# A change to a kernel

A Trainium2 kernel in raw Bass. Each change is traced through the code before it is run; then its result is given, and at the end why.

## The inputs

The reference program's inputs, by name, type and shape:

~~~text
x: float32 [4, 512, 512]
ctx_2048: float32 [4, 512, 512]
mask_BxS2_bk0: bool [4, 512]
L0_attn_in_proj_w: float32 [2320, 512]
L0_attn_out_proj_w: float32 [512, 1024]
L0_attn_D: float32 [16]
L0_attn_dt_bias: float32 [16]
L0_attn_A_log: float32 [16]
L0_attn_bnorm_w: float32 [128]
L0_attn_cnorm_w: float32 [128]
L0_attn_ln_w: float32 [512]
L0_attn_ln_b: float32 [512]
L0_ffn_W_r: float32 [512, 1]
L0_ffn_b_r: float32 [1]
L0_ffn_W1: float32 [512, 2048]
L0_ffn_b1: float32 [2048]
L0_ffn_W2: float32 [2048, 512]
L0_ffn_b2: float32 [512]
L0_ffn_position_ids: int32 [4, 1024]
L0_ffn_cache_position: int32 [1024]
L1_attn_weight_qkv: float32 [768, 512]
L1_attn_weight_proj: float32 [512, 512]
L1_ffn_w1: float32 [1408, 512]
L1_ffn_w2: float32 [512, 1408]
L1_ffn_w3: float32 [1408, 512]
~~~

## The kernel

This version passes the check below. Parts that the changes do not touch are left out, as marked.

~~~python
from contextlib import ExitStack
import numpy as np
import concourse.bass as bass
from concourse import mybir
F32 = mybir.dt.float32
F32R = mybir.dt.float32r
BF16 = mybir.dt.bfloat16
F8 = mybir.dt.float8e4
U32 = mybir.dt.uint32
U8 = mybir.dt.uint8
U16 = mybir.dt.uint16
ALU = mybir.AluOpType
# ... lines 13 to 16 left out
BATCH, SEQ, D = 4, 512, 512
NT = BATCH * SEQ // P
TPB = SEQ // P
# ... lines 20 to 25 left out
FIRST_TURNS, LAST_TURN = 3, NT - 1
# ... lines 27 to 35 left out
ASCALE = float(AHD) ** -0.5
HID = 1408
KH = HID // P
ABS, QUARTERS = 8, 4
MAGIC = 1.5 * 2.0 ** 23
FP8_MAX = 448.0
HANDED_ON = {"squared": ("bc_squared", NT), "d_mean": ("bc_turned", NT), "e_mean": ("bcT_ready", NT),
             "f_mean": ("pair_done", NT), "e_centred": ("cb_ready", NT), "e_back": ("xs_ready", 2 * NT), "f_centred": ("sums_done", NT),
             "f_scale": ("ex_ready", NT), "f_rounded": ("y_skip", NT), "h_scale": ("x_scaled", NT),
             "oT_lo": ("z_ready", 2 * NT), "wproj_hi": ("yT_hi", 2 * NT), "wproj_lo": ("yT_lo", 2 * NT),
             "h_rounded": ("out_done", NT), "h_gain": ("bc_scaled", NT), "v_ready": ("y_done", 2 * NT),
             "q_step": ("y_gated", 2 * NT), "v_mean": ("y_added", 2 * NT),
             "tops_made": ("z_tanh", 2 * NT), "limits_made": ("dt_log", 3 * NT), "limits_turned": ("bc_rms", 2 * NT),
             "scale_step": ("cum_done", NT), "weighed": ("cum_kept", NT), "picked": ("neg_cum", NT),
             "pT_lo": ("decay_exp", 4 * NT), "ctx_lo": ("w_ready", 4 * NT), "early_h": ("xs_weighted", 3 * BATCH),
             "e_scales": ("un_split", NT - FIRST_TURNS), "at_step": ("y_split", 2 * LAST_TURN),
             "qkv_done": ("un_out", 16 * (NT - FIRST_TURNS)), "qkv_ready": ("un_back", 16 * (NT - FIRST_TURNS)),
             "crossed": ("y_out", 32 * LAST_TURN), "h_done": ("y_back_0", 16 * LAST_TURN),
             "o_turned": ("y_back_1", 16 * LAST_TURN)}
def behind(n, lags):
    return [n - lag if 0 <= n - lag < NT else None for lag in range(lags)]
class Waits:
    def __init__(self, engine, sig):
        self.engine, self.sig, self.seen = engine, sig, {}
    def wait_ge(self, name, count):
        if self.seen.get(name, 0) < count:
            self.engine.wait_ge(self.sig(name), count + HANDED_ON.get(name, (name, 0))[1])
            self.seen[name] = count
class Steps:
    def __init__(self):
        self.n = 0
    def next(self):
        self.n += 1
        return self.n
class Banks:
    def __init__(self, banks, held):
# ... lines 72 to 80 left out
        long, after = self.held[key[0]]
# ... lines 82 to 103 left out
def decoder_kernel(nc, x_in, ctx_in, ctxT_in, mask_in, win_in, wout_in, d_in, dtb_in, alog_in, bw_in, cw_in,
                   lnw_in, lnb_in, wr_in, br_in, w1_in, b1_in, w2_in, b2_in, wqkv_in, wproj_in,
                   f1_in, f2_in, f3_in, out):
    with ExitStack() as top:
        signals = {}
        def sig(name):
            name = HANDED_ON.get(name, (name, 0))[0]
            if name not in signals:
                signals[name] = top.enter_context(nc.semaphore(name))
            return signals[name]
        banks = Banks([top.enter_context(nc.psum_tensor(f"bank{i}", [P, 512], F32)) for i in range(8)], {
            "un": (0.5, 4.5), "proj0": (1.5, 7), "proj_x": (2.8, 2), "proj_z": (2.8, 3), "bcT": (0.3, 2.5),
            "sums": (0.6, 2), "cum": (0.3, 2), "pair": (0.3, 2), "off": (0.9, 3), "y": (1.8, 3), "state": (0.9, 3),
            "yT": (0.5, 7.5), "out": (5.5, 2), "u": (0.5, 2.5), "scores": (3.5, 3), "p": (0.5, 3), "read": (2.6, 3),
# ... lines 118 to 141 left out
        un_planes = Region(nc, lo_start, ph.at).ring("un_planes", 2, [P, 2, D], U16)
# ... lines 143 to 147 left out
        un_rows = nc.dram_tensor("un_rows", (NT, P, 2, D), U16)
        y_rows = nc.dram_tensor("y_rows", (NT, 2, P, 2, 512), U16)
# ... lines 150 to 181 left out
        def y_planes(k, n):
            return planes_in(zs[k % 2][:, n * 512:(n + 1) * 512])
        def turned_halves(ap):
            return ap.bitcast(U16).rearrange("p (k r) -> p k r", r=2 * P)
        def turned_y(k, n):
            return banks.of["yT", k, n][:] if k == LAST_TURN else y[k % 2][:, n * 512:(n + 1) * 512]
# ... lines 188 to 242 left out
        before = ph.one("before", [P, P])
# ... lines 244 to 335 left out
        for n in range(NT):
# ... lines 337 to 341 left out
            o_whole.append((("o_begun", n + 1), ("o_added", ADDS[n] + 1), ("o_added", ADDS[n] + 2), last)[s])
            pv_added += [("o_added", ADDS[n] + 1), ("o_added", ADDS[n] + 2), last][:s]
# ... lines 344 to 350 left out
        def tensor_program(e):
# ... lines 352 to 372 left out
            def project(i, n):
# ... lines 374 to 382 left out
                product(bank[:, 0:b - a], [pair for k in range(KD) for pair in thrice(
                    hi[:, k, :], lo[:, k, :], win_hi[:, k, a:b], win_lo[:, k, a:b])]).then_inc(sig("projected"), 1)
            def turn_bc(m):
                bank = banks.claim(w, ("bcT", m), "bcT_ready", m + 1)
                w.wait_ge("bc_scaled", m + 1)
                for n in range(2):
                    made = e.transpose(bank[:, n * P:(n + 1) * P], bc_half(m, n)[:], ident[:])
                made.then_inc(sig("bc_turned"), 1)
            def sums(m):
                bank = banks.claim(w, ("sums", m), "ex_ready", m + 1)
                w.wait_ge("consts", 8)
                w.wait_ge("dt_step", 4 * m + 4)
                logs = dt[m % 2][:, 2, :]
                for n in sums_of(m):
                    made = e.matmul(bank[:, n * NH:(n + 1) * NH], (upto, beyond)[n][:], logs, start=True, stop=True)
                made.then_inc(sig("sums_done"), 1)
# ... lines 399 to 403 left out
            def pair(m):
                bank = banks.claim(w, ("pair", m), "cb_ready", m + 1)
                if m == 1:
                    keep_busy(bank, 8)
                w.wait_ge("bcT_ready", m + 1)
                e.matmul(bank[:, 0:P], cb[:], cT[:], start=True, stop=True).then_inc(sig("pair_done"), 1)
            def off_product(m, n):
                if m % TPB == 0:
                    return
                oi, _ = order_of(m)
                bank = banks.claim(w, ("off", m, n), "off_scaled", 2 * oi + n + 1)
                w.wait_ge("bcT_ready", m + 1)
                w.wait_ge("state_ready", 2 * oi + 2)
                e.matmul(bank[:], cT[:], state[:, n * 512:(n + 1) * 512], start=True, stop=True).then_inc(
                    sig("off_done"), 1)
            def y_product(m, n):
                bank = banks.claim(w, ("y", m, n), "y_added", 2 * m + n + 1)
                w.wait_ge("xs_ready", 2 * m + 2)
                for j in range(NH // 2):
                    h = n * NH // 2 + j
                    w.wait_ge("w_ready", NG * m + h // HG + 1)
                    made = e.matmul(bank[:, j * HD:(j + 1) * HD], wgt[h // HG][:, h % HG, :],
                                    xs[m % 2][:, h * HD:(h + 1) * HD], start=True, stop=True)
                made.then_inc(sig("y_done"), 1)
            def state_product(m):
                if m % TPB == TPB - 1:
                    return
                _, si = order_of(m)
                for n in range(2):
                    bank = banks.claim(w, ("state", m, n), "state_ready", 2 * si + n + 1)
                    w.wait_ge("xs_weighted", si + 1)
                    e.matmul(bank[:], bs[m % 2][:], xs[m % 2][:, n * 512:(n + 1) * 512],
                             start=True, stop=True).then_inc(sig("state_done"), 1)
            def turn_y(k, n):
                bank = banks.claim(w, ("yT", k, n), "yT_lo", 2 * k + n + 1)
                w.wait_ge("y_gated", 2 * k + n + 1)
                turn(bank, y[k % 2][:, n * 512:(n + 1) * 512], 4, ident).then_inc(sig("y_turned"), 1)
            def mix_out(k):
# ... lines 442 to 444 left out
                product(bank[:], [pair for c in range(DI // P) for pair in thrice(
                    yT_hi[:, c * P:(c + 1) * P], yT_lo[:, c * P:(c + 1) * P], wout_hi[:, c, :],
                    wout_lo[:, c, :])]).then_inc(sig("out_done"), 1)
            def turn_u(i):
                bank = banks.claim(w, ("u", i), "uT_hi", NT + i + 1)
                w.wait_ge("u_ready", NT + i + 1)
                turn(bank, b_u[i % 2], KD, ident).then_inc(sig("u_turned"), 1)
            def scores(i):
                b = i // TPB
                bank = banks.claim(w, ("scores", i), "masked", i + 1)
                w.wait_ge("uT_hi", NT + i + 1)
                w.wait_ge(f"ctxT_loaded_{b}", 16)
                uT = b_uT[i % 2]
                product(bank[:], [(uT[:, k * P:(k + 1) * P], wq[:, b, k, :]) for k in range(KD)]).then_inc(
                    sig("scored"), 1)
            turn_un(0)
            project(0, 0)
            project(0, 1)
            project(0, 2)
            project(0, 3)
            running(0)
            sums(0)
            turn_un(1)
            project(0, 4)
# ... lines 469 to 514 stand in the diff
                bank = banks.claim(w, ("p", i), "pT_lo", i + 1)
                w.wait_ge("exped", i + 1)
                turn(bank, sc[i % 3], TPB, ident).then_inc(sig("p_turned"), 1)
            def recall(i):
                b = i // TPB
                bank = banks.claim(w, ("read", i), "x_recalled", i + 1)
                if i in (6, 10, 14):
                    keep_busy(bank, 6)
                w.wait_ge("pT_lo", i + 1)
                for k in range(TPB):
                    w.wait_ge("ctx_lo", 2 * b + k // 2 + 1)
                    cols = slice(k * P, (k + 1) * P)
                    made = product(bank[:], thrice(pT_hi[i % 2][:, cols], pT_lo[:, cols], ctx_hi[:, k, :],
# ... lines 528 to 616 left out
            scores(1)
            turn_p(0)
            turn_limits(0)
            scores(2)
            spread_tops(0)
            turn_p(1)
            for n in range(3, NT + 7):
# ... lines 624 to 631 left out
                if t1 is not None and t1 > 2:
                    scores(t1)
# ... lines 634 to 643 left out
                if t0 is not None:
                    turn_u(t0)
# ... lines 646 to 711 left out
            def turn_o(n):
                bank = banks.claim(w, ("o", n), "oT_lo", n + 1)
                w.wait_ge(*o_whole[n])
                turn(bank, o[n % 2], KD, ident).then_inc(sig("o_turned"), 1)
# ... lines 716 to 732 left out
            def e_product(n):
# ... lines 734 to 737 left out
                product(bank[:], [(eT[:, k * P:(k + 1) * P], wq[:, i // TPB, k, :]) for k in range(KD)]).then_inc(
                    sig("crossed"), 1)
# ... lines 740 to 744 left out
            def turn_last_h(p):
# ... lines 746 to 748 left out
                turn(bank, f_h[(NT - 1) % 2][:, a:b], (b - a) // P, ident).then_inc(sig("o_turned"), 1)
            def f_up(n):
                for p, (a, b) in enumerate(parts):
# ... lines 752 to 757 left out
                    product(bank[:, 0:b - a], [(fqT[n % 6][:, k * P:(k + 1) * P], f3[:, k, a:b]) for k in range(KD)]
                            ).then_inc(sig("h_done"), 1)
# ... lines 760 to 800 left out
        def vector_program(e):
            w, own = Waits(e, sig), Steps()
            def a_stats(g):
# ... lines 804 to 815 left out
            def normal(i):
                b, c = divmod(i, TPB)
                w.wait_ge("stat_step", stats_by(group_of(i)))
                if i:
                    w.wait_ge("uT_lo", i)
                e.tensor_scalar(un[:], x[i][:], a_mv[b % 2][:, c, 0:1], a_rs[b % 2][:, 2, c:c + 1],
                                ALU.subtract, ALU.mult).then_inc(sig("u_ready"), 1)
            def scale_un(i):
                bank = un if i >= FIRST_TURNS else banks.of["un", i]
                w.wait_ge("ln_loaded", 32)
                if i >= FIRST_TURNS:
                    w.wait_ge("un_back", 16 * (i - FIRST_TURNS + 1))
# ... lines 828 to 833 left out
            def low_uT(i):
                w.wait_ge("uT_hi", i + 1)
                e.tensor_tensor(a_uT_lo[i % 2][:].rearrange("p k n -> p (k n)"), un[:],
                                a_uT_hi[i % 2][:].bitcast(F32).rearrange("p k n -> p (k n)"),
                                ALU.subtract).then_inc(sig("uT_lo"), 1)
            def low_piece(n):
                w.wait_ge("win_hi", n + 1)
                hi, lo, _, _ = todo[n]
                e.tensor_tensor(lo, piece_view(n), hi.bitcast(F32), ALU.subtract).then_inc(sig("win_lo"), 1)
            def dt_raw(i):
                bank = banks.of["proj0", i, 0]
                w.wait_ge("x_first", 48)
                w.wait_ge("bc_squared", i + 1)
                if i:
                    w.wait_ge("dt_step", 4 * i)
                e.tensor_tensor(dt[i % 2][:, 0, :], bank[:, 2 * DS:2 * DS + NH], dtb[:], ALU.add).then_inc(
                    sig("dt_step"), 1)
            def scale_bc(i):
                bank = banks.of["proj0", i, 0]
                w.wait_ge("bc_rms", 2 * i + 2)
                for n in range(2):
                    made = e.tensor_scalar(bc_half(i, n)[:], bank[:, n * DS:(n + 1) * DS],
                                           sq[i % 2][:, 2 + n:3 + n], None, ALU.mult)
                made.then_inc(sig("bc_scaled"), 1)
            def turned_bc(m):
# ... lines 859 to 867 left out
            def mask_pair(m):
                w.wait_ge("consts", 8)
                w.wait_ge("pair_done", m + 1)
                e.tensor_tensor(cb[:], banks.of["pair", m][:, 0:P], upto[:], ALU.mult).then_inc(sig("cb_ready"), 1)
            def clamp_decay(m, q):
                w.wait_ge("neg_cum", m + 1)
                w.wait_ge("cum_spread", 16 * (m + 1))
                if m:
                    w.wait_ge("y_done", 2 * (m - 1) + q // 2 + 1)
                for j in range(HG):
                    h = q * HG + j
                    made = e.tensor_scalar(wgt[q][:, j, :], cum_all[:, h, :], neg[m % 2][:, h:h + 1], 0.0, ALU.add, ALU.min)
                made.then_inc(sig("clamped"), 1)
            def weigh_pair(m, q):
                G = NG * m + q
                w.wait_ge("decay_exp", G + 1)
                w.wait_ge("cb_ready", m + 1)
                e.tensor_tensor(wgt[q][:], wgt[q][:], cb[:].unsqueeze(1).broadcast_to([P, HG, P]), ALU.mult).then_inc(
                    sig("w_ready"), 1)
            def scale_off(m, n):
# ... lines 888 to 910 left out
            def gate_z(i, n):
                part = zs[i % 2][:, n * 512:(n + 1) * 512]
                w.wait_ge("z_tanh", 2 * i + n + 1)
                e.scalar_tensor_tensor(out=part, in0=part, scalar=1.0, in1=banks.of["proj_z", i, 3 + n][:],
                                       op0=ALU.add, op1=ALU.mult).then_inc(sig("z_ready"), 1)
# ... lines 916 to 924 left out
            def add_state(m):
# ... lines 926 to 939 left out
            def low_yT(k, n):
                cols = slice(n * 512, (n + 1) * 512)
                w.wait_ge("yT_hi", 2 * k + n + 1)
                e.tensor_tensor(yT_lo[:, cols], turned_y(k, n), yT_hi[:, cols].bitcast(F32),
                                ALU.subtract).then_inc(sig("yT_lo"), 1)
# ... lines 945 to 957 left out
            a_stats(0)
            normal(0)
            scale_un(0)
            low_piece(0)
            low_uT(0)
            low_piece(1)
            low_piece(2)
            a_stats(1)
            dt_raw(0)
            low_piece(3)
            normal(1)
            low_piece(4)
            scale_bc(0)
            scale_un(1)
            gate_z(0, 0)
            low_uT(1)
            gate_z(0, 1)
            w.wait_ge("small_loaded", 48)
            e.tensor_tensor(bcw[:], bw[:], cw[:], ALU.mult).then_inc(sig("mixer_consts"), 1)
            normal(2)
            turned_bc(0)
            clamp_decay(0, 0)
            clamp_decay(0, 1)
# ... lines 981 to 1052 stand in the diff
                    add_state(m)
            dotted = []
            def to_fp8(val, tmp, done, n):
                if n:
                    w.wait_ge(done, n)
                e.tensor_scalar(tmp.bitcast(U32), val.bitcast(U32), 0x7F800000, None, ALU.bitwise_and).then_inc(
                    sig("vector_step"), 1)
                w.wait_ge("vector_step", own.next())
                e.tensor_scalar(tmp, tmp, 2.0 ** -6, 1.5 * 2.0 ** 20, ALU.max, ALU.mult).then_inc(
                    sig("vector_step"), 1)
                w.wait_ge("vector_step", own.next())
                e.tensor_tensor(val, val, tmp, ALU.add).then_inc(sig("vector_step"), 1)
                w.wait_ge("vector_step", own.next())
                e.tensor_tensor(val, val, tmp, ALU.subtract).then_inc(sig(done), 1)
            def mask_scores(i):
# ... lines 1068 to 1072 left out
                e.tensor_tensor_reduce(sc[i % 3][:], banks.of["scores", i][:], hidden[b][:], 1.0, -3e38, ALU.add,
# ... lines 1074 to 1357 left out
            def attend_add(n, t):
# ... lines 1359 to 1362 left out
                else:
                    w.wait_ge("o_added", ADDS[n] + 1)
                w.wait_ge("pv_ready", PVS[n] + t)
                e.tensor_tensor(o[n % 2][:], o[n % 2][:], pv[(PVS[n] + t - 1) % 2][:], ALU.add).then_inc(
                    sig("o_added"), 1)
# ... lines 1368 to 1415 left out
            def f_gate(n, p):
                a, b = parts[p]
                w.wait_ge("g_ready", 3 * n + p + 1)
                w.wait_ge("h_done", 3 * n + p + 1)
# ... lines 1420 to 1434 left out
            def last_quantise():
                a, b = parts[1]
                w.wait_ge("o_turned", NT + 2)
# ... lines 1438 to 1459 left out
            for n in range(NT + 15):
# ... lines 1461 to 1500 left out
                if t5 is not None:
                    add_to_x(t5, "e", "crossed", d_mv[2][t5 % 2], "f", "x_crossed")
# ... lines 1503 to 1518 left out
        def scalar_program(e):
            w = Waits(e, sig)
            def high_piece(n):
                w.wait_ge(f"land_{lands[n]}", 16 * (rounds[n] + 1))
                e.activation(todo[n][0], piece_view(n), ACT.Copy).then_inc(sig("win_hi"), 1)
            def scale_x(i):
                b, c = divmod(i, TPB)
                w.wait_ge("stat_step", more_by(group_of(i)))
                w.wait_ge("u_ready", i + 1)
                e.activation(x[i][:], x[i][:], ACT.Identity, bias=a_rs[b % 2][:, 4, c:c + 1],
                             scale=a_rs[b % 2][:, 3, c:c + 1]).then_inc(sig("x_scaled"), 1)
            def split_un(i):
                if i < FIRST_TURNS:
                    return
# ... lines 1533 to 1542 stand in the diff
                    w.wait_ge("projected", 5 * (i - 1))
                e.activation(a_uT_hi[i % 2][:].rearrange("p k n -> p (k n)"), un[:], ACT.Copy).then_inc(sig("uT_hi"), 1)
            def square_bc(i):
                bank = banks.of["proj0", i, 0]
                w.wait_ge("projected", 5 * i + 1)
                if i:
                    w.wait_ge("bc_turned", i)
                if i >= 2:
                    w.wait_ge("state_done", 2 * state_count(i - 2))
                for n in range(2):
                    made = e.activation(bc_half(i, n)[:], bank[:, n * DS:(n + 1) * DS], ACT.Square,
                                        accum_out=sq[i % 2][:, n:n + 1])
                made.then_inc(sig("bc_squared"), 1)
# ... lines 1556 to 1558 left out
                e.activation(lg, raw, ACT.Abs).then_inc(sig("dt_log"), 1)
                w.wait_ge("dt_log", 3 * i + 1)
                e.activation(lg, lg, ACT.Exp, scale=-1.0).then_inc(sig("dt_log"), 1)
                w.wait_ge("dt_log", 3 * i + 2)
                e.activation(lg, lg, ACT.Ln, bias=1.0).then_inc(sig("dt_log"), 1)
            def keep_xs(i, n):
                w.wait_ge("projected", 5 * i + 2 + n)
                if i >= 2:
                    w.wait_ge("y_done", 2 * (i - 2) + 2)
                    w.wait_ge("y_skip", i - 1)
                    w.wait_ge("state_done", 2 * state_count(i - 2))
                e.activation(xs[i % 2][:, n * 512:(n + 1) * 512], banks.of["proj_x", i, 1 + n][:], ACT.Copy).then_inc(
                    sig("xs_ready"), 1)
            def tanh_z(i, n):
                w.wait_ge("projected", 5 * i + 4 + n)
                if i >= 2:
                    w.wait_ge("y_out", 32 * (i - 1))
                e.activation(zs[i % 2][:, n * 512:(n + 1) * 512], banks.of["proj_z", i, 3 + n][:], ACT.Tanh,
                             scale=0.5).then_inc(sig("z_tanh"), 1)
            def exp_sums(m):
                w.wait_ge("sums_done", m + 1)
                if m >= 2:
                    w.wait_ge("off_scaled", 2 * off_count(m - 2))
                    w.wait_ge("xs_weighted", state_count(m - 2))
                if m >= 2:
                    w.wait_ge("clamped", NG * (m - 1))
                e.activation(neg[m % 2][:], banks.of["sums", m][:, 0:NH], ACT.Copy, scale=-1.0).then_inc(
                    sig("neg_cum"), 1)
                cols = slice(0, (sums_of(m)[-1] + 1) * NH)
                e.activation(ex[m % 2][:].rearrange("p a h -> p (a h)")[:, cols], banks.of["sums", m][:, cols],
                             ACT.Exp).then_inc(sig("ex_ready"), 1)
            def keep_cum(i):
                w.wait_ge("cum_done", i + 1)
# ... lines 1592 to 1594 left out
            def exp_decay(m, q):
                G = NG * m + q
                w.wait_ge("clamped", G + 1)
                flat = wgt[q][:].rearrange("p a b -> p (a b)")
                e.activation(flat, flat, ACT.Exp).then_inc(sig("decay_exp"), 1)
            def high_yT(k, n):
                if k == LAST_TURN:
# ... lines 1602 to 1619 left out
            def square_u(i):
                square_rows(i, "u", b_mv[i % 2])
            def square_v(i):
                square_rows(i, "v", c_mv[i % 2])
            def normal_u(i):
                mv = b_mv[i % 2]
                w.wait_ge("u_rstd", 3 * i + 3)
                if i >= 2:
                    w.wait_ge("u_turned", FIRST_TURNS + i - 1)
                e.activation(b_u[i % 2][:], x[i][:], ACT.Identity, bias=mv[:, 4:5], scale=mv[:, 3:4]).then_inc(
                    sig("u_ready"), 1)
            def keep_uT(i):
                w.wait_ge("u_turned", FIRST_TURNS + i + 1)
                if i >= 2:
                    w.wait_ge("scored", i - 1)
                e.activation(b_uT[i % 2][:], banks.of["u", i][:], ACT.Copy).then_inc(sig("uT_hi"), 1)
            high_piece(0)
            high_uT(0)
            high_piece(1)
            square_bc(0)
            high_piece(2)
            high_piece(3)
            w.wait_ge("x_first", 48)
            e.activation(nega[:], nega[:], ACT.Exp).then_inc(sig("nega_exp"), 1)
            log_dt(0)
            high_piece(4)
            keep_xs(0, 0)
            keep_xs(0, 1)
            keep_cum(0)
            exp_sums(0)
            tanh_z(0, 0)
            high_uT(1)
            tanh_z(0, 1)
            scale_x(0)
            scale_x(1)
# ... lines 1655 to 1710 stand in the diff
                if c == 0 and b >= 2:
                    w.wait_ge("route_turn", 4 * b - 5)
                e.activation(u3[b % 2][:, c, :], x[i][:], ACT.Identity, bias=route[b][:, 0, c:c + 1],
                             scale=route[b][:, 1, c:c + 1]).then_inc(sig("v_ready"), 1)
            def exp_scores(i):
                s = sm[i % 3]
                w.wait_ge("bias_ready", i + 1)
                e.activation(sc[i % 3][:], sc[i % 3][:], ACT.Exp, bias=s[:, 1:2], scale=SCALE,
                             accum_out=s[:, 3:4]).then_inc(sig("exped"), 1)
            def keep_pT(i):
                w.wait_ge("p_turned", i + 1)
                if i >= 2:
                    w.wait_ge("recalled", i - 1)
# ... lines 1724 to 1778 left out
            for n in range(NT + 7):
# ... lines 1780 to 1782 left out
                if t0 is not None and t0 > 3:
                    square_u(t0)
# ... lines 1785 to 1790 left out
                if t1 is not None and t1 > 2:
                    keep_uT(t1)
                if n == 2:
# ... lines 1794 to 1798 left out
                    square_u(3)
# ... lines 1800 to 1861 left out
            def high_du(n):
                w.wait_ge("u_turned", NT + FIRST_TURNS + n + 1)
# ... lines 1864 to 1877 left out
            def high_oT(n):
                w.wait_ge("o_turned", n + 1)
                w.wait_ge("attended", n)
                e.activation(oT_hi[:], banks.of["o", n][:], ACT.Copy).then_inc(sig("oT_ready"), 1)
            def keep_eT(n):
                w.wait_ge("eu_turned", n + 1)
                w.wait_ge("crossed", n)
# ... lines 1885 to 1897 left out
            def d_normal(n):
                w.wait_ge("d_rstd", 3 * n + 3)
                if n:
                    w.wait_ge("u_turned", NT + FIRST_TURNS + n)
# ... lines 1902 to 1940 left out
            def f_quantise(n):
                w.wait_ge("f_rounded", n + 1)
                w.wait_ge("x_routed", NT)
                if n == NT - 1:
                    w.wait_ge("u_turned", 2 * NT + FIRST_TURNS + 1)
                    w.wait_ge("h_done", 3 * n - 15)
# ... lines 1947 to 1956 left out
            def h_quantise(n):
                if n == NT - 1:
                    w.wait_ge("f_done", NT - 2)
                    for p in (0, 2):
                        a, b = parts[p]
                        w.wait_ge("o_turned", NT + p + 1)
# ... lines 1963 to 2015 left out
        def gpsimd_program(e):
# ... lines 2017 to 2027 left out
            def stats(g):
# ... lines 2029 to 2037 left out
            def more_stats(g):
# ... lines 2039 to 2049 left out
            def root_bc(i):
                s = sq[i % 2]
                w.wait_ge("bc_squared", i + 1)
                e.tensor_scalar(s[:, 0:2], s[:, 0:2], 1.0 / DS, EPS, ALU.mult, ALU.add).then_inc(sig("bc_rms"), 1)
                w.wait_ge("bc_rms", 2 * i + 1)
                e.tensor_tensor(s[:, 2:4], s[:, 0:2], mhalf[:, 0:2], ALU.pow).then_inc(sig("bc_rms"), 1)
# ... lines 2056 to 2091 left out
            def weigh_xs(m):
                if m % TPB == TPB - 1:
                    return
                w.wait_ge("y_skip", m + 1)
                w.wait_ge("ex_ready", m + 1)
                w.wait_ge("y_done", 2 * m + 2)
                e.tensor_tensor(by_head(xs[m % 2][:]), by_head(xs[m % 2][:]), heads(ex[m % 2][:, 1, :], 0, NH),
                                ALU.mult).then_inc(sig("xs_weighted"), 1)
# ... lines 2100 to 2113 left out
            def mean_u(i):
                row_mean(i, "u", "x_mixed", b_sum[:, i:i + 1], b_mv[i % 2])
            def mean_v(i):
                row_mean(i, "v", "x_recalled", c_mv[i % 2][:, 0:1], c_mv[i % 2])
            def deviation_u(i):
                mv = b_mv[i % 2]
                row_deviation(i, "u", mv, mv[:, 3:4], mv[:, 4:5], "u_ready")
# ... lines 2121 to 2123 left out
            def hide_masked(n):
# ... lines 2125 to 2130 left out
                e.tensor_scalar(hidden[b][:], masks[b][:], -1.0, 1e30, ALU.add, ALU.mult).then_inc(
                    sig("hidden"), 1)
            diagonal(ident[:], 0.0, ALU.not_equal, -1, 1, 1.0, "consts", 0)
            e.memset(ones[:], 1.0).then_inc(sig("consts"), 1)
            e.memset(mhalf[:], -0.5).then_inc(sig("consts"), 1)
            diagonal(upto[:], 1.0, ALU.is_ge, 1, -1, 0.0, "consts", 4)
            diagonal(beyond[:], 1.0, ALU.is_gt, -1, 1, 0.0, "consts", 6)
            w.wait_ge("consts", 8)
            stats(0)
            stats(1)
            root_bc(0)
            decay_logs(0)
            more_stats(0)
            more_stats(1)
# ... lines 2145 to 2182 stand in the diff
                    return
                shift, scale, acc = (route[b][:, k, :] for k in (0, 1, 5))
                w.wait_ge("picked", b + 1)
                w.wait_ge("route_turn", 4 * b + 2)
                w.wait_ge("v_ready", TPB * b + TPB)
                e.tensor_scalar(acc, selected(b), -1.0, 1.0, ALU.mult, ALU.add).then_inc(sig("kept_ready"), 1)
                w.wait_ge("kept_ready", 4 * b + 1)
                e.tensor_tensor(scale, scale, acc, ALU.mult).then_inc(sig("kept_ready"), 1)
                e.tensor_tensor(shift, shift, acc, ALU.mult).then_inc(sig("kept_ready"), 1)
                w.wait_ge("kept_ready", 4 * b + 3)
                e.tensor_scalar(scale, scale, 1.0, 1.0, ALU.add, ALU.mult).then_inc(sig("kept_ready"), 1)
            def by_block(b, n, scale):
                part = wq[:, b].rearrange("p k n -> p (k n)")[:, n * 2 * SEQ:(n + 1) * 2 * SEQ]
                return part.rearrange("p (g n) -> p g n", n=P), bscale[:, b, scale, n * 2 * KD:(n + 1) * 2 * KD] \
# ... lines 2197 to 2223 left out
            for n in range(NT + 7):
# ... lines 2225 to 2229 left out
                if t2 is not None and t2 > 0:
                    hide_masked(t2)
# ... lines 2232 to 2235 left out
                if t0 is not None and t0 > 2:
                    mean_u(t0)
# ... lines 2238 to 2241 left out
                if t1 is not None and t1 > 2:
                    deviation_u(t1)
# ... lines 2244 to 2269 left out
            def attend_begin(n):
                w.wait_ge("at_step", 6 * n + 6)
                if n >= 2:
                    w.wait_ge("o_turned", n - 1)
# ... lines 2274 to 2284 left out
            def attend_last(n):
# ... lines 2286 to 2288 left out
                w.wait_ge("o_added", ADDS[n] + 2)
# ... lines 2290 to 2367 left out
        def sync_program(e):
            w = Waits(e, sig)
            def load_x(b):
                for i in range(max(1, b * TPB), (b + 1) * TPB):
                    e.dma_start(x[i][:], x_in[i]).then_inc(sig(f"x_loaded_{b}"), 16)
            def load_piece(n):
                if rounds[n]:
                    w.wait_ge("win_lo", lands[:n].index(lands[n]) + 1)
                e.dma_start(piece_view(n), todo[n][2]).then_inc(sig(f"land_{lands[n]}"), 16)
            def spread_cum(i):
                w.wait_ge("cum_kept", i + 1)
                e.dma_start(cum_rows.ap()[i].rearrange("(h n) -> h n", n=P), cum[:]).then_inc(sig("cum_out"), 16)
                w.wait_ge("cum_out", 16 * (i + 1))
                if i:
                    w.wait_ge("clamped", NG * i)
                else:
                    w.wait_ge("win_lo", 1)
                e.dma_start(cum_all[:].rearrange("p h n -> p (h n)"), cum_rows.ap()[i:i + 1, :].broadcast_to(
                    [P, NH * P])).then_inc(sig("cum_spread"), 16)
# ... lines 2387 to 2400 stand in the diff
            def load_memory(b):
                if b < in_win:
                    w.wait_ge("projected", len(cuts) * NT)
                else:
                    w.wait_ge("x_mixed", NT)
                if b == BATCH - 1:
                    w.wait_ge("ctx_lo", 2)
                e.dma_start(wq[:, b], ctxT_in[b]).then_inc(sig(f"ctxT_loaded_{b}"), 16)
                if b:
                    w.wait_ge("x_mixed", NT)
                if b >= 2:
                    w.wait_ge("hidden", b - 1)
                e.dma_start(masks[b][:], mask_in[b:b + 1, :].broadcast_to([P, SEQ])).then_inc(
                    sig(f"mask_loaded_{b % 2}"), 16)
# ... lines 2415 to 2437 left out
            load_x(0)
            load_piece(3)
            w.wait_ge("x_first", 16)
            for dst, src in ((dtb, dtb_in), (nega, alog_in)):
                e.dma_start(dst[:], src.broadcast_to([P, NH])).then_inc(sig("x_first"), 16)
            load_piece(4)
            e.dma_start(dvec[:], d_in.broadcast_to([P, NH])).then_inc(sig("small_loaded"), 16)
            for dst, src in ((bw, bw_in), (cw, cw_in)):
                e.dma_start(dst[:], src).then_inc(sig("small_loaded"), 16)
            load_piece(5)
            load_piece(6)
            spread_cum(0)
            load_x(1)
            for i in range(1, NT + 2):
                m, k = i - 1, i - 2
# ... lines 2453 to 2465 stand in the diff
            e.dma_start(wr[:], wr_in.broadcast_to([P, D])).then_inc(sig("small_loaded"), 16)
            e.dma_start(br[:], br_in.broadcast_to([P, 1])).then_inc(sig("small_loaded"), 16)
            load_memory(1)
            e.dma_start(b1[:], b1_in).then_inc(sig("small_loaded"), 16)
            e.dma_start(b2[:], b2_in.broadcast_to([P, D])).then_inc(sig("small_loaded"), 16)
            for f in range(WCHUNKS):
                load_chunk(f)
            load_stage(0, 0)
            load_stage(0, 1)
            load_memory(2)
            load_memory(3)
            for f in range(WCHUNKS, KF):
                load_chunk(f)
# ... lines 2479 to 2489 left out
            def turn_fq(n):
                w.wait_ge("fq_ready", n + 1)
                if n >= 6:
                    w.wait_ge("h_done", 3 * n - 15)
# ... lines 2494 to 2563 left out
~~~

## The check

Each version is built for the chip and then run in the instruction-level simulator with its race detector on. The run must end, and the outputs must be finite and agree with the reference within bounds. A version can fail by a data race, a semaphore race, a deadlock, NaN or inf, wrong values, a read of memory that it has not written, or a refusal by the build. The simulator fills memory that was never written with NaN and refuses most reads of bytes that still belong to an earlier tile. The race detector takes semaphore waits and drains, with what follows from them, as order. Queue order serves between TensorE's matmuls and transposes, except in the row-tile case below; on another engine it does not order a compute instruction's write after an earlier compute instruction's read, whatever the distance. It also counts as data races, when nothing orders them, two engines on one PSUM bank and 32-partition quadrant, reads included; two matmuls from different row tiles of one tiling mode into one bank and quadrant; and two Pool instructions in which different Q7 cores both read or both write the same 16 partitions, the cores being counted from each operand's start partition. A wait on an engine's compute instruction covers its earlier compute instructions. Most reads of SBUF or PSUM bytes last written under another tensor's name are refused, padding included.

## Change 1, to the kernel above

~~~diff
--- before.py
+++ after.py
@@ -469,46 +469,47 @@
             for i in range(1, NT + 2):
                 m, k = i - 1, i - 2
                 new, mix, old = i < NT, m < NT, 0 <= k
+                if mix:
+                    turn_bc(m)
+                if k == LAST_TURN:
+                    turn_y(k, 0)
+                if i == 2:
+                    state_product(0)
                 if new:
                     project(i, 0)
-                if i == 2:
-                    state_product(0)
                 if mix:
-                    turn_bc(m)
+                    pair(m)
+                if k == LAST_TURN:
+                    turn_y(k, 1)
+                if new:
+                    project(i, 1)
                 if i + 1 < FIRST_TURNS:
                     turn_un(i + 1)
-                if k == LAST_TURN:
-                    turn_y(k, 0)
-                if mix:
-                    pair(m)
                 if new:
-                    project(i, 1)
                     project(i, 2)
                 if mix:
                     off_product(m, 0)
+                    off_product(m, 1)
                 if new:
+                    sums(i)
                     running(i)
-                    sums(i)
-                if k == LAST_TURN:
-                    turn_y(k, 1)
+                    project(i, 3)
                 if mix:
                     y_product(m, 0)
-                if new:
-                    project(i, 3)
+                if i == NT + 1:
+                    scores(0)
+                if i == NT:
+                    turn_u(0)
+                if mix:
+                    y_product(m, 1)
                 if new:
                     project(i, 4)
-                if mix:
-                    off_product(m, 1)
-                    y_product(m, 1)
+                if i == NT + 1:
+                    turn_u(2)
                 if i == NT:
-                    turn_u(0)
-                if i == NT + 1:
-                    scores(0)
-                    turn_u(2)
+                    turn_u(1)
                 if old:
                     mix_out(k)
-                if i == NT:
-                    turn_u(1)
                 if mix and m > 0:
                     state_product(m)
             def turn_p(i):
@@ -981,72 +982,77 @@
             for i in range(1, NT + 2):
                 m, k = i - 1, i - 2
                 new, mix, old = i < NT, m < NT, 0 <= k
+                if mix and i > 1:
+                    turned_bc(m)
                 if 2 < i < NT - 1:
                     normal(i + 1)
-                if mix and i > 1:
-                    turned_bc(m)
+                if i == 2:
+                    add_state(0)
+                if i == 1:
+                    mask_pair(0)
+                if i == 2:
+                    low_piece(6)
                 if mix:
                     clamp_decay(m, 2)
+                if i == NT:
+                    add_state(m - 1)
+                if mix and i > 1:
+                    mask_pair(m)
+                if new:
+                    dt_raw(i)
+                if mix:
                     clamp_decay(m, 3)
                 if i == 2:
-                    add_state(0)
-                if i == 2:
-                    low_piece(6)
+                    a_stats(2)
+                if new:
+                    scale_bc(i)
+                if i == 1:
+                    weigh_pair(0, 0)
+                    weigh_pair(0, 1)
+                if mix and i > 1:
+                    weigh_pair(m, 0)
+                if i + 1 < NT:
+                    scale_un(i + 1)
                 if i == NT:
-                    add_state(m - 1)
                     add_mixed(k - 1)
                 if i == 1:
-                    mask_pair(0)
-                    weigh_pair(0, 0)
-                    weigh_pair(0, 1)
-                if new:
-                    dt_raw(i)
-                    scale_bc(i)
+                    low_piece(5)
                 if mix and i > 1:
-                    mask_pair(m)
-                if i + 1 < NT:
-                    scale_un(i + 1)
-                if mix and i > 1:
-                    weigh_pair(m, 0)
                     weigh_pair(m, 1)
-                if i == 2:
-                    a_stats(2)
-                if i == 1:
-                    low_piece(5)
-                if old:
-                    low_yT(k, 0)
-                if mix:
-                    scale_off(m, 0)
-                if i + 1 < NT:
-                    low_uT(i + 1)
                 if mix:
                     weigh_pair(m, 2)
+                if mix and new:
+                    weigh_pair(m, 3)
                 if i == NT:
                     weigh_pair(m, 3)
                 if mix:
+                    scale_off(m, 0)
+                if old:
+                    low_yT(k, 0)
+                    low_yT(k, 1)
+                if mix:
                     gate_y(m, 0)
-                if new:
-                    gate_z(i, 0)
-                if mix and new:
-                    weigh_pair(m, 3)
-                if old:
-                    low_yT(k, 1)
+                    scale_off(m, 1)
+                if i + 1 < NT:
+                    low_uT(i + 1)
+                if i == 1:
+                    normal(3)
                 if i > 1 and i + 3 < NT and (i + 3) % TPB == 0:
                     a_stats((i + 3) // TPB + 1)
                 if new:
-                    gate_z(i, 1)
-                if i == 1:
-                    normal(3)
-                if mix:
-                    scale_off(m, 1)
+                    gate_z(i, 0)
                 if mix:
                     gate_y(m, 1)
+                if new:
+                    clamp_decay(i, 0)
+                if mix:
                     decay_state(m)
                 if new:
-                    clamp_decay(i, 0)
                     clamp_decay(i, 1)
                 if i == NT + 1:
                     memory_limits(0)
+                if new:
+                    gate_z(i, 1)
                 if old and i != NT - 1:
                     add_mixed(k)
                 if mix and i not in (1, NT - 1):
@@ -1533,10 +1539,14 @@
                 w.wait_ge("u_ready", i + 1)
                 w.wait_ge("projected", 5 * (i - 1))
                 e.activation(un_planes[i % 2][:], halves_of(un[:]), ACT.Copy).then_inc(sig("un_split"), 1)
+                w.wait_ge("un_split", i - FIRST_TURNS + 1)
+                e.dma_start(un_rows.ap()[i], un_planes[i % 2][:]).then_inc(sig("un_out"), 16)
             def split_y(k, n):
                 w.wait_ge("y_gated", 2 * k + n + 1)
                 e.activation(y_planes(k, n), halves_of(y[k % 2][:, n * 512:(n + 1) * 512]), ACT.Copy).then_inc(
                     sig("y_split"), 1)
+                w.wait_ge("y_split", 2 * k + n + 1)
+                e.dma_start(y_rows.ap()[k, n], y_planes(k, n)).then_inc(sig("y_out"), 16)
             def high_uT(i):
                 w.wait_ge("un_scaled", i + 1)
                 if i >= 2:
@@ -1655,56 +1665,63 @@
             for i in range(1, NT + 2):
                 m, k = i - 1, i - 2
                 new, mix, old = i < NT, m < NT, 0 <= k
-                if i + 1 < NT:
-                    split_un(i + 1)
-                if i + 1 < NT:
-                    scale_x(i + 1)
                 if i == 1:
                     high_piece(5)
                 if mix:
                     exp_decay(m, 0)
+                if i + 1 < NT:
+                    split_un(i + 1)
+                if new:
+                    square_bc(i)
                 if mix:
                     exp_decay(m, 1)
                 if new:
-                    square_bc(i)
-                if mix:
-                    exp_decay(m, 2)
-                    exp_decay(m, 3)
-                if new:
                     log_dt(i)
-                if i == 1:
-                    high_piece(6)
-                if i + 1 < NT:
-                    high_uT(i + 1)
-                if new:
-                    keep_xs(i, 0)
-                    keep_xs(i, 1)
                 if old:
                     high_yT(k, 0)
                 if new:
+                    keep_xs(i, 0)
+                if i + 1 < NT:
+                    scale_x(i + 1)
+                if mix:
+                    exp_decay(m, 2)
+                if old:
+                    high_yT(k, 1)
+                if new:
                     keep_cum(i)
-                    exp_sums(i)
-                    tanh_z(i, 0)
                 if i == NT:
                     square_u(0)
+                if i == 1:
+                    high_piece(6)
+                if new:
+                    keep_xs(i, 1)
+                if mix:
+                    exp_decay(m, 3)
+                if i == NT:
                     square_u(1)
-                if old:
-                    high_yT(k, 1)
+                if i + 1 < NT:
+                    high_uT(i + 1)
                 if i == NT:
                     normal_u(0)
+                    keep_uT(0)
+                if new:
+                    tanh_z(i, 0)
+                    exp_sums(i)
+                if i == NT:
                     normal_u(1)
-                    square_u(2)
-                    keep_uT(0)
+                if m < LAST_TURN:
+                    split_y(m, 0)
                 if i == NT + 1:
-                    keep_uT(1)
                     normal_u(2)
-                    keep_uT(2)
                 if new:
                     tanh_z(i, 1)
                 if m < LAST_TURN:
-                    split_y(m, 0)
-                if m < LAST_TURN:
                     split_y(m, 1)
+                if i == NT + 1:
+                    keep_uT(1)
+                    keep_uT(2)
+                if i == NT:
+                    square_u(2)
             def normal_v(i):
                 b, c = divmod(i, TPB)
                 w.wait_ge("v_rstd", 3 * i + 3)
@@ -2145,38 +2162,40 @@
             for i in range(1, NT + 2):
                 m = i - 1
                 new, mix = i < NT, m < NT
-                if new:
-                    root_bc(i)
+                if i > 2 and i + 2 < NT and (i + 2) % TPB == 0:
+                    stats((i + 2) // TPB + 1)
+                if i == NT:
+                    mean_u(0)
                 if mix and i > 1:
                     skip_y(m)
                 if new:
+                    root_bc(i)
                     decay_logs(i)
                 if i == 1:
                     skip_y(m)
-                if i > 2 and i + 2 < NT and (i + 2) % TPB == 0:
-                    stats((i + 2) // TPB + 1)
-                    more_stats((i + 2) // TPB + 1)
                 if i == NT:
+                    deviation_u(0)
                     w.wait_ge("projected", len(cuts) * NT)
-                    mean_u(0)
                     mean_u(1)
-                    hide_masked(0)
+                    deviation_u(1)
                 if mix:
                     add_off(m, 0)
-                if i == 2:
-                    stats(2)
-                    more_stats(2)
                 if i == NT:
-                    deviation_u(0)
-                    deviation_u(1)
-                    mean_u(2)
+                    hide_masked(0)
                 if mix:
                     whole_decay(m)
                     add_off(m, 1)
+                    weigh_xs(m)
+                if i == NT:
+                    mean_u(2)
+                if i == 2:
+                    stats(2)
+                if i > 2 and i + 2 < NT and (i + 2) % TPB == 0:
+                    more_stats((i + 2) // TPB + 1)
+                if i == 2:
+                    more_stats(2)
                 if i == NT:
                     deviation_u(2)
-                if mix:
-                    weigh_xs(m)
             def keep_factors(n):
                 b, c = divmod(n, TPB)
                 if c < TPB - 1:
@@ -2387,14 +2406,10 @@
             def turn_un(i):
                 if i < FIRST_TURNS:
                     return
-                w.wait_ge("un_split", i - FIRST_TURNS + 1)
-                e.dma_start(un_rows.ap()[i], un_planes[i % 2][:]).then_inc(sig("un_out"), 16)
                 w.wait_ge("un_out", 16 * (i - FIRST_TURNS + 1))
                 e.dma_start_transpose(turned_halves(un[:]), un_rows.ap()[i].rearrange("p t d -> (p t) d")).then_inc(
                     sig("un_back"), 16)
             def turn_y(k, n):
-                w.wait_ge("y_split", 2 * k + n + 1)
-                e.dma_start(y_rows.ap()[k, n], y_planes(k, n)).then_inc(sig("y_out"), 16)
                 w.wait_ge("y_out", 16 * (2 * k + n + 1))
                 e.dma_start_transpose(turned_halves(y[k % 2][:, n * 512:(n + 1) * 512]),
                                       y_rows.ap()[k, n].rearrange("p t d -> (p t) d")).then_inc(sig(f"y_back_{n}"), 16)
@@ -2453,13 +2468,12 @@
                 new, mix, old = i < NT, m < NT, 0 <= k
                 if i + 1 < NT:
                     turn_un(i + 1)
+                if i < BATCH - 1:
+                    load_x(i + 1)
+                if new:
+                    spread_cum(i)
                 if m < LAST_TURN:
                     turn_y(m, 0)
-                if new:
-                    spread_cum(i)
-                if i < BATCH - 1:
-                    load_x(i + 1)
-                if m < LAST_TURN:
                     turn_y(m, 1)
             load_memory(0)
             w.wait_ge("x_mixed", NT)
~~~

### Trace

1. The hunks, in order.
- Tensor loop i = 1..17: `turn_bc`, `state_product(0)`, `turn_y(LAST_TURN, n)`, `off_product(m, 1)`, `sums`, `running` and the tail turns are reordered. PSUM claims follow the new order.
- Vector loop: `turned_bc`, `mask_pair`, `dt_raw`, `scale_bc`, `weigh_pair`, `low_yT`, `gate_z`, `clamp_decay` and others are reordered.
- Scalar helpers: `split_un` and `split_y` now wait on their own split and issue the stores to `un_rows` and `y_rows`, raising `un_out` and `y_out` by 16.
- Scalar loop: reordered; `split_y(m, 0)` now precedes `tanh_z(i, 1)`.
- Pool loop: `stats`, `skip_y`, `root_bc`, `mean_u`, `deviation_u`, `weigh_xs` are reordered.
- Sync helpers: `turn_un` and `turn_y` lose the split waits and the stores, keeping the `un_out` and `y_out` waits and the transposes.
- Sync loop: `load_x`, then `spread_cum`, now precede `turn_y(m, 0)`.

2. Tensor order: can it block? At i = 1 `turn_bc(0)` needs `bc_scaled` 1, from `scale_bc(0)` before the loop. At i = 9, m = 8, it needs `bc_scaled` 9, which vector raised in iteration 8. `state_product(0)` at i = 2 needs `xs_weighted` 1, from Pool's `weigh_xs(0)` at i = 1. `sums(i)` needs `dt_step` 4i+4, reached through `dt_raw(i)`, scalar `log_dt(i)` and Pool `decay_logs(i)`, none of which waits on `running(i)` in its printed lines. At i = 16 `turn_u(0)` needs `u_ready` 17 from `normal_u(0)`; scalar reaches that after `exp_decay(15, 3)`, which needs vector's clamps only. No cycle in the printed waits. The bodies of `Banks` are left out, so the banks chosen by the new claim order cannot be computed.

3. Vector and scalar against each other, middle trip i = 9, m = 8. `scale_un(10)` needs `un_back` for 10. Scalar's `split_un(10)` stands after only `exp_decay(8, 0)`, which needs `clamped` 33; vector raised that at the end of iteration 8. Its other waits are `u_ready` 11, from `normal(10)`, and `projected` 45, from tile 8. `clamp_decay(9, 0)` needs `cum_spread` 160 and `neg_cum` 10: scalar's `keep_cum(9)` and `exp_sums(9)` both stand before `split_y(8, 0)`. Sync issues `spread_cum(9)` before `turn_y(8, 0)`, and its `clamped` 36 comes from `clamp_decay(8, 3)`. `gate_z(9, 1)` now follows `clamp_decay(9, 1)`, and `tanh_z(9, 1)` follows `split_y(8, 0)`, which needs `y_gated` 17 from `gate_y(8, 0)`, earlier on vector. No cycle here.

4. Does `un_planes[i % 2]` get overwritten while its store still reads it? `split_un(5)` uses slot 1, as `split_un(3)` did. It waits on `projected` 20, so tile 3 is projected, which followed `uT_hi` for 3, `un_scaled`, `un_back` and sync's wait `un_out` ≥ 16. The store of 3 has landed. Closed.

5. Does moving the `un_rows` store leave its source unready, or let two stores share `un_out` in flight? Source: `w.wait_ge("un_split", i - FIRST_TURNS + 1)` precedes the store on scalar. Sharing: store 4 comes after `u_ready` 5, from `normal(4)`, which holds `w.wait_ge("uT_lo", i)` = 4. That is `low_uT(3)`, which follows `uT_hi` 4, `un_scaled`, `un_back` 16 and hence `un_out` 16. Only one `un` store is ever in flight, so `un_out` ≥ 32 can be met only by stores 3 and 4. Closed by `normal`'s `uT_lo` wait.

6. The same question for `y_out`. Formerly sync did, per half: store, `w.wait_ge("y_out", 16 * (2 * k + n + 1))`, transpose, and only then the next half's store. The wait stood between any two stores. Now scalar issues both:
`e.dma_start(y_rows.ap()[k, n], y_planes(k, n)).then_inc(sig("y_out"), 16)`
with nothing on `y_out` after it. First trip, i = 1, m = 0: `split_y(0, 0)` issues store A, `tanh_z(1, 1)` runs, `split_y(0, 1)` issues store B. Sync's `turn_y(0, 0)` waits `y_out` ≥ 16, meant for A alone.

7. Does something else order A's completion before B's issue? The scalar waits between are `projected` 6 (from `project(1, 4)`), `y_gated` 2 and `y_split` 2. `tanh_z`'s `y_out` wait is skipped at i = 1. At i = 9 it asks for 32·8 = 256, the stores of k = 0..7, not the half just issued for k = 8. `project(1, 4)` needs the input tile's planes and the weights, not `y_rows`. The body of `gate_y` is left out; a wait there on half 0's store is not in any printed line, and producing half 1 of `y` does not consume `y_rows`. Sync's wait for A sits on sync and holds back nothing on scalar: consumers of `y_back_0` for k = 0 are in iteration 2. No printed wait orders A's landing before B's issue.

8. What does sharing mean? The Trainium skill's page on DMA says a DMA's 16 increments come from engines finishing independently, that only the full 16 means landed, and that two DMAs in flight on one semaphore let a threshold pass before the earlier one has landed. It also says completion is not FIFO per issuing engine. So with A and B both in flight, `y_out` ≥ 16 may be met partly by B's increments. The same holds at k = 8: base 256, wait 272, with increments from both halves. `turn_y(8, 0)` may then read `y_rows[8, 0]` before it has landed, and write over `y`.

9. Across k: could store (1, 0) be in flight with (0, 1)? `tanh_z(2, 0)` stands before `split_y(1, 0)` and waits `y_out` ≥ 32, the whole of k = 0. So the pair of one k is the only overlap. The total waits 32·(i−1) remain sound. The last pair is k = 14, issued at i = 15.

10. Remaining places. Sync's removed `y_split` wait is covered through scalar's own wait plus the store, if the `y_out` wait identifies the right store; that is exactly what fails for n = 0. The transposes still both come from sync, so only one transposing queue exists. `y_back_0` and `y_back_1` are separate semaphores for the halves, while the stores have one. At i = 17 `keep_uT(1)` and `keep_uT(2)` follow `turn_u(1)`, `scores(0)` and `turn_u(2)` in tensor order; no cycle. `weigh_xs(m)` before `mean_u(2)` still has its `y_done` 2m+2 wait.

11. Weighing. The reorderings show no cycle in printed waits. The certain structural defect is `y_out`: sync's wait for the first half can be met by increments of two unordered DMAs from k = 0 on. A semaphore race is expected to be named first; the early read of `y_rows` is the data race behind it. The doubt left is whether the hidden `gate_y` orders the halves, or whether the detector takes two stores of one queue as ordered.

Verdict before the run: it fails with a semaphore race (chance of passing: 21 in 100).

### Result

The version failed with a semaphore race.

~~~text
SemaphoreRace: Activation (I-8798) increments semaphore 177:y_out from 16 to 32 and is not ordered after SP (I-12532)'s wait for it >= 16, which can be met by Activation (I-8792) (incremented it to 16) and also by this update: on hardware the wait may pass after either.
~~~

## Trying a fix

Step 6 found it: Activation I-8792 is the half-0 store raising `y_out` to 16, I-8798 the half-1 store raising it to 32, SP I-12532 the wait in `turn_y(0, 0)`. Half 1's store must wait for half 0's. `un_out` is ordered, by step 5.

~~~diff
--- before.py
+++ after.py
@@ -1547,4 +1547,5 @@
                     sig("y_split"), 1)
                 w.wait_ge("y_split", 2 * k + n + 1)
+                w.wait_ge("y_out", 16 * (2 * k + n))
                 e.dma_start(y_rows.ap()[k, n], y_planes(k, n)).then_inc(sig("y_out"), 16)
             def high_uT(i):
~~~

Each store now starts after every earlier `y_out` increment, so sync's threshold can be met only by the store it names. The total stays 32 per tile, so `crossed` inherits the same count. Scalar waits only on stores it has already issued, which adds no cycle. The remaining risk is a fault hidden behind this one, such as a PSUM claim in the new order or `mean_u(0)` now standing before Pool's `projected` wait. Chance of passing: 77 in 100.

The patched version passed the check.

The run confirms the cause; the patched version was not run on a chip. The patch cures the fault and leaves the stores on scalar, but gives up the overlap of the two halves' stores. For n = 0 the wait adds nothing: at k = 0 the count is 0, and from k = 1 on `tanh_z` has already waited for 32·k. "Half 1's store must wait for half 0's" is too strong: a semaphore for each half would also separate the counts.

## Why change 1 failed

The rule comes from the check's message and the Trainium skill's page on DMA: increments of two in-flight DMAs on one semaphore mix, so a threshold can pass before the earlier one has landed. Before the change, sync's own `y_out` wait stood between any two stores. On a chip the result could be wrong, since the transpose could read `y_rows[0, 0]` early; this was not run.

The trace in hindsight. The forecast was right, by the right cause. Steps 6 to 8 decided it.

Step 7's "`tanh_z`'s `y_out` wait is skipped at i = 1" holds because of `if i >= 2`, and 32·8 = 256 at i = 9 is right. Step 5's `un_out` argument through `normal`'s `uT_lo` wait holds, and the patched version leaves `un_out` as it was. One number is false: step 7's `projected` 6 should be 10, since `tanh_z(1, 1)` waits for `5 * i + 4 + n`, which `project(1, 4)` raises; the argument does not rest on it.

Step 7 left `gate_y` open and step 11 asked whether one queue orders the stores; the message settles both, since it finds that the wait for 16 can also be met by the second store's update, so nothing orders that update after the wait or after the first store's increments. Step 2 left the choice of banks open, since the `Banks` bodies are not printed. The patched version keeps the reorderings, so the check found no fault in them.

To carry over. When DMAs move from an engine that waited after each one to another engine, recheck every threshold on their shared semaphore. Where a wait counts one DMA but not another that can be in flight with it, give the two separate semaphores, or start the uncounted one only after that wait or after the increments that it counts. A wait for the total of both needs neither.
